# A change to a kernel

A Trainium2 kernel in Tile for eight cores. Each change is traced through the code before it is run; then its result is given, and at the end why.

## The inputs

From the reference program:

~~~python
kernel_name = 'mk_prb_d2_jaxref_r8_00fd4c'
~~~

The reference program's inputs, by name, type and shape, before any split over the cores:

~~~text
L0_attn_query: bfloat16 [2, 512, 256]
L0_attn_w_q: bfloat16 [256, 2048]
L0_attn_b_q: bfloat16 [2048]
L0_attn_w_k: bfloat16 [256, 2048]
L0_attn_b_k: bfloat16 [2048]
L0_attn_w_v: bfloat16 [256, 2048]
L0_attn_b_v: bfloat16 [2048]
L0_attn_w_o: bfloat16 [2048, 256]
L0_attn_b_o: bfloat16 [256]
L0_ffn_sim_matrix: bfloat16 [256, 32]
L0_ffn_gates: bfloat16 [32]
L0_ffn_w_q: bfloat16 [32, 64, 256]
L0_ffn_w_k: bfloat16 [32, 64, 256]
L0_ffn_w_v: bfloat16 [32, 64, 256]
L0_ffn_o_weights: bfloat16 [32, 64, 256]
L1_attn_Wq: bfloat16 [256, 256]
L1_attn_bq: bfloat16 [256]
L1_attn_Wk: bfloat16 [256, 256]
L1_attn_bk: bfloat16 [256]
L1_attn_Wv: bfloat16 [256, 256]
L1_attn_bv: bfloat16 [256]
L1_attn_Wo: bfloat16 [256, 256]
L1_attn_bo: bfloat16 [256]
L1_ffn_gate_weight: bfloat16 [8, 256]
L1_ffn_gate_up_proj: bfloat16 [8, 1024, 256]
L1_ffn_down_proj: bfloat16 [8, 256, 512]
~~~

## The kernel

This version passes the check below. Parts that the changes do not touch are left out, as marked.

~~~python
import math
from contextlib import ExitStack
import ml_dtypes
import numpy as np
import concourse.bass as bass
import concourse.tile as tile
from concourse import mybir
from concourse.libnrt import (
    PhysicalAddress,
    get_dma_mask_from_physical,
    logical_to_physical_core_id,
)
BF = mybir.dt.bfloat16
F32 = mybir.dt.float32
U32 = mybir.dt.uint32
POOL = mybir.EngineType.Pool
ALU = mybir.AluOpType
ACTF = mybir.ActivationFunctionType
AX = mybir.AxisListType
NEG = -1e30
C8 = ("core_a", "core_b", "hbm")
C4 = ("core_b", "hbm")
# ... lines 23 to 35 left out
def _peers(arm):
    base = arm.logical - arm.logical % 8
    res = []
    for r in range(8):
        ph = logical_to_physical_core_id(base + r, arm.node_id_4)
        res.append((PhysicalAddress.from_phys(ph), get_dma_mask_from_physical(arm.pa.phys, ph)))
    return res
def _pick(masks, per):
    taken = 0
    res = [0] * len(masks)
    for k in sorted(range(len(masks)), key=lambda i: bin(masks[i]).count("1")):
        free = [e for e in range(16) if (masks[k] >> e) & 1 and not (taken >> e) & 1][:per]
        assert len(free) == per, (masks, per)
        res[k] = sum(1 << e for e in free)
        taken |= res[k]
    return res
def _consts():
# ... lines 53 to 56 left out
    id32 = (p[:, None] % 32 == np.arange(32)[None, :]).astype(np.float32)
# ... lines 58 to 63 left out
    iota8 = np.tile(np.arange(8, dtype=np.float32)[None, :], (128, 1))
# ... lines 65 to 84 left out
    for r in range(4):
        for n in range(4):
            pos = 128 * n + 32 * r + np.arange(32) - 511
            a = -256.0 * ((-pos) // 256)
            krow[0:3, n // 2, r, :, n % 2, :] = a
            krow[3:6, n // 2, r, :, n % 2, :] = pos - a
    qk = np.stack([qrow.reshape(6, 2048), krow.reshape(6, 2048)], axis=1).astype(ml_dtypes.bfloat16)
    return cb, cf, maske, qk
def kernel(tc, ins, outs):
    nc = tc.nc
    PE, ACT, DVE, GP, SP = nc.tensor, nc.scalar, nc.vector, nc.gpsimd, nc.sync
    ET = mybir.EngineType
    I = ins
# ... lines 98 to 105 left out
    with (
        tc.sbuf_pool(name="sb", bufs=1) as sb,
        tc.sbuf_pool(name="wk", bufs=3) as wk,
        tc.psum_pool(name="psA", bufs=4) as psA,
        tc.psum_pool(name="psB", bufs=2) as psB,
        tc.psum_pool(name="psC", bufs=2) as psC,
        tc.manual_schedule(engines={ET.PE, ET.Activation, ET.DVE, ET.Pool, ET.SP}),
    ):
        def T(shape, dt, name):
            return sb.tile(shape, dt, name=name)
        def two(shape, dt, name):
            return [T(shape, dt, name + "ab"[k]) for k in range(2)]
        recv1 = two([128, 2, 256], BF, "recv1")
        XT = two([128, 8, 2, 64], BF, "XT")
        recvK = two([70, 4, 4, 64], BF, "recvK")
        recvV = two([128, 2, 256], BF, "recvV")
        recv3 = two([128, 4, 256], BF, "recv3")
        recv4 = two([64, 8, 256], BF, "recv4")
        xt = T([128, 4, 256], BF, "xt")
        xr = x[0].rearrange("(n p) c -> p n c", p=128)
# ... lines 126 to 131 left out
        wsb = {}
        for nm in ("q", "k", "v"):
            wsb[nm] = T([128, 2, 512], BF, "w" + nm)
        SP.dma_start(out=wsb["q"][:], in_=I["L0_attn_w_q"].rearrange("(a p) f -> p a f", p=128))
        ACT.dma_start(out=wsb["k"][:], in_=I["L0_attn_w_k"].rearrange("(a p) f -> p a f", p=128))
# ... lines 137 to 143 left out
        gatb = T([128, 32], BF, "gatb")
        SP.dma_start(out=gatb[:], in_=I["L0_ffn_gates"].rearrange("(o e) -> o e", o=1).to_broadcast([128, 32]))
        wo = T([128, 4, 256], BF, "wo")
        SP.dma_start(out=wo[:], in_=I["L0_attn_w_o"].rearrange("(h p) f -> p h f", p=128))
# ... lines 148 to 167 left out
        for t, nm in ((w1k, "Wk"), (w1v, "Wv"), (w1q, "Wq")):
# ... lines 169 to 171 left out
        for k, nm in enumerate(("bq", "bk", "bv")):
# ... lines 173 to 176 left out
        qkv = qk_d[:, 0, :].rearrange("p (g n c) -> p g n c", g=4, n=4)
# ... lines 178 to 186 left out
        id32 = cb[:, 320:352]
        hmk = cb[:, 352:416]
# ... lines 189 to 210 left out
        def ln0_stats(hf):
            for t in (2 * hf, 2 * hf + 1):
                st = wk.tile([128, 6], F32, name="bnst")
                DVE.bn_stats(out=st[:], in_=xt[:, t, :])
                DVE.bn_aggr(out=mv0[:, t, :], in_=st[:])
            ve = T([128, 2], F32, "ve0%d" % hf)
            DVE.tensor_scalar(out=ve[:], in0=mv0[:, 2 * hf:2 * hf + 2, 1], scalar1=1e-5, scalar2=None, op0=ALU.add)
            GP.tensor_tensor(out=rs0[:, 2 * hf:2 * hf + 2], in0=ve[:], in1=mh[:], op=ALU.pow)
        def ln0_norm(hf):
            for t in (2 * hf, 2 * hf + 1):
                DVE.tensor_scalar(out=xnb[:, t, :], in0=xt[:, t, :], scalar1=mv0[:, t, 0:1], scalar2=rs0[:, t:t + 1], op0=ALU.subtract, op1=ALU.mult)
        def ln0_T(hf):
            pt = psB.tile([128, 2, 256], BF, name="tpb", tag="b")
            for a in range(2):
                for t in range(2):
                    PE.transpose(pt[:, a, t * 128:(t + 1) * 128], xnb[:, 2 * hf + t, a * 128:(a + 1) * 128], ident)
            DVE.tensor_copy(out=xnT[:, :, 256 * hf:256 * hf + 256], in_=pt[:])
        bT = T([128, 12], F32, "bT")
        bqs = T([128, 4], F32, "bqs")
        def bias0():
            pb = psC.tile([128, 12], BF, name="pbias", tag="c")
            PE.transpose(pb[:], brow[:], ident[0:12, 0:12])
            DVE.tensor_copy(out=bT[:], in_=pb[:])
            DVE.tensor_scalar(out=bqs[:], in0=bT[:, 0:4], scalar1=SC0, scalar2=None, op0=ALU.mult)
        qT = T([128, 4, 512], BF, "qT")
        kT = T([128, 4, 512], BF, "kT")
        vv = T([128, 4, 512], BF, "vv")
        def qk_proj(h, hf):
            c0 = 256 * hf
            pq = psA.tile([128, 512], F32, name="pq", tag="a")
            for k, nm in enumerate("qk"):
                for a in range(2):
                    PE.matmul(pq[:, 256 * k:256 * k + 256], lhsT=wsb[nm][:, a, h * 128:(h + 1) * 128], rhs=xnT[:, a, c0:c0 + 256], start=a == 0, stop=a == 1)
            ACT.activation(out=qT[:, h, c0:c0 + 256], in_=pq[:, 0:256], func=ACTF.Identity, bias=bqs[:, h:h + 1], scale=SC0)
            ACT.activation(out=kT[:, h, c0:c0 + 256], in_=pq[:, 256:512], func=ACTF.Identity, bias=bT[:, 4 + h:5 + h])
        def v_proj(t):
            pv = psA.tile([128, 512], F32, name="pv", tag="a")
            for a in range(2):
                PE.matmul(pv[:], lhsT=xnT[:, a, t * 128:(t + 1) * 128], rhs=wsb["v"][:, a, :], start=a == 0, stop=a == 1)
            DVE.tensor_copy(out=vv[:, t, :], in_=pv[:])
        OT = two([128, 4, 256], BF, "OT")
        class Unit:
            def mx(self):
                self.nm = wk.tile([128, 1], F32, name="nm", bufs=6)
                DVE.tensor_reduce(out=self.nm[:], in_=self.S[:, 0:self.N], axis=AX.X, op=ALU.max, negate=True)
            def e(self):
                N = self.N
                self.P = wk.tile([128, 512], BF, name="P", bufs=5)
                rsum = wk.tile([128, 1], F32, name="rsum", bufs=6)
                ACT.activation(out=self.P[:, 0:N], in_=self.S[:, 0:N], func=ACTF.Exp, bias=self.nm[:], accum_out=rsum[:])
                self.rr = wk.tile([128, 1], F32, name="rr", bufs=8)
                DVE.reciprocal(out=self.rr[:], in_=rsum[:])
                if self.dc is not None:
                    self.D = wk.tile([128, 32], BF, name="D", bufs=5)
                    DVE.tensor_scalar(out=self.D[:], in0=self.dc, scalar1=self.rr[:], scalar2=None, op0=ALU.mult)
            def evac(self, pp, eng):
                N = self.N
                self.PT = wk.tile([128, 512], BF, name="PT", bufs=4)
                if eng:
                    ACT.copy(out=self.PT[:, 0:N], in_=pp[:, 0:N])
                else:
                    DVE.tensor_copy(out=self.PT[:, 0:N], in_=pp[:, 0:N])
        pos = {}
        class U0(Unit):
            def __init__(self, h, n):
                self.h, self.n, self.N, self.dc = h, n, 128 * (n + 1), None
            def s(self):
                h, n, N = self.h, self.n, self.N
                self.S = psA.tile([128, 512], F32, name="S", tag="a")
                PE.matmul(self.S[:, 0:N], lhsT=qT[:, h, n * 128:(n + 1) * 128], rhs=kT[:, h, 0:N], start=True, stop=True)
                PE.matmul(self.S[:, N - 128:N], lhsT=ident, rhs=maskd, start=False, stop=True, skip_group_check=True)
                self.mx()
            def t(self):
                pp = psB.tile([128, 512], BF, name="pp", tag="b")
                for kb in range(self.n + 1):
                    PE.transpose(pp[:, kb * 128:(kb + 1) * 128], self.P[:, kb * 128:(kb + 1) * 128], ident)
                self.evac(pp, 0)
            def p(self):
                h, n = self.h, self.n
                n2 = n % 2
                if n2 == 0:
                    pos[0] = psC.tile([128, 2, 128], F32, name="po", tag="c")
                    pos[1] = []
                po = pos[0]
                pos[1].append(self.rr)
                for kb in range(n + 1):
                    PE.matmul(po[:, n2, :], lhsT=self.PT[:, kb * 128:(kb + 1) * 128], rhs=vv[:, kb, h * 128:(h + 1) * 128], start=kb == 0, stop=kb == n)
                if n2:
                    self.O = wk.tile([128, 2, 128], BF, name="On", bufs=3)
                    for k in range(2):
                        ACT.activation(out=self.O[:, k, :], in_=po[:, k, :], func=ACTF.Copy, scale=pos[1][k][:])
            def q(self):
                h, n = self.h, self.n
                if n % 2:
                    pt = psB.tile([128, 2, 128], BF, name="pot", tag="b")
                    for k in range(2):
                        PE.transpose(pt[:, k, :], self.O[:, k, :], ident)
                    dst = OT[n // 2][:, h, :].rearrange("p (j n i) -> p n j i", n=2, j=4)
                    src = pt[:].rearrange("p n (j i) -> p n j i", j=4)
                    DVE.tensor_scalar(out=dst, in0=src, scalar1=bT[:, 8 + h:9 + h], scalar2=None, op0=ALU.add)
        wvd = T([128, 2, 64], BF, "wvd")
        wodT = T([128, 2, 64], BF, "wodT")
        wod = T([64, 256], BF, "wod")
        cT = T([64, 128], BF, "cT")
        def gating():
# ... lines 316 to 318 left out
            mr = T([128, 4], F32, "mr")
            DVE.tensor_tensor(out=mr[:], in0=rs0[:], in1=mv0[:, :, 0], op=ALU.mult)
            mrp = T([128, 4, 2], BF, "mrp")
            DVE.tensor_copy(out=mrp[:, :, 0], in_=mr[:])
            DVE.tensor_tensor(out=mrp[:, :, 1], in0=mr[:], in1=mrp[:, :, 0], op=ALU.subtract)
            ps = psC.tile([128, 3, 2], F32, name="psr", tag="c")
# ... lines 325 to 327 left out
            for t in range(4):
                PE.matmul(ps[:, 2, :], lhsT=onesb[:], rhs=mrp[:, t, :], start=t == 0, stop=t == 3)
            yield
            sm = T([128, 2, 33], F32, "sm")
            simf = T([128, 2, 32], F32, "simf")
            GP.tensor_copy(out=simf[:], in_=simb[:])
            DVE.tensor_tensor(out=sm[:, :, 0:32], in0=simb[:], in1=simb[:], op=ALU.mult)
            s3 = T([128, 3], F32, "s3")
            DVE.tensor_reduce(out=s3[:], in_=ps[:], axis=AX.X, op=ALU.add)
            sr = T([128, 2], F32, "sr")
            DVE.tensor_scalar(out=sr[:], in0=s3[:, 0:2], scalar1=s3[:, 2:3], scalar2=None, op0=ALU.subtract)
            DVE.tensor_tensor(out=sm[:, :, 32], in0=sr[:], in1=sr[:], op=ALU.mult)
            srb = T([128, 2, 128], F32, "srb")
            for a in range(2):
                DVE.tensor_scalar(out=srb[:, a, :], in0=onesf[:], scalar1=sr[:, a:a + 1], scalar2=None, op0=ALU.mult)
            pn = psC.tile([128, 72], F32, name="pn", tag="c")
# ... lines 344 to 359 left out
            pr = psC.tile([128, 33], F32, name="prn", tag="c")
# ... lines 361 to 406 left out
            R = T([128, 4], BF, "R")
            DVE.tensor_scalar(out=R[:], in0=rm, scalar1=ec[:], scalar2=None, op0=ALU.mult)
            yield
            for src, dst in ((fv, wvd), (fo, wodT)):
                pw = psC.tile([128, 2, 16, 4], F32, name="pw", tag="c")
# ... lines 412 to 416 left out
            pz = psC.tile([64, 256], BF, name="pz", tag="c")
# ... lines 418 to 426 left out
            pc = psC.tile([64, 128], F32, name="pc", tag="c")
            for a in range(2):
                PE.matmul(pc[:], lhsT=wvd[:, a, :], rhs=xoT[:, a, :, :].rearrange("p n i -> p (n i)"), start=a == 0, stop=a == 1)
            DVE.tensor_copy(out=cT[:], in_=pc[:])
            yield
        guT = T([128, 2, 1024], BF, "guT")
        dpT = T([128, 4, 256], BF, "dpT")
        gwT = T([128, 2, 8], BF, "gwT")
        bT1 = T([64, 12], F32, "bT1")
        def ffn_prep():
            pgw = psC.tile([128, 32], BF, name="pgw", tag="c")
# ... lines 438 to 440 left out
            DVE.tensor_copy(out=gwT[:].rearrange("p a e -> p (a e)"), in_=pgw[:, 0:16])
            DVE.tensor_copy(out=bT1[:], in_=pgw[0:64, 16:28])
            yield
            for a in range(2):
                for hh in range(2):
                    pt = psC.tile([128, 512], BF, name="ptw", tag="c")
                    for t in range(4):
                        PE.transpose(pt[:, t * 128:(t + 1) * 128], gu[:, 4 * hh + t, a * 128:(a + 1) * 128], ident)
                    DVE.tensor_copy(out=guT[:, a, 512 * hh:512 * hh + 512], in_=pt[:])
                    yield
            for t2 in range(2):
                pt = psC.tile([128, 2, 256], BF, name="ptw", tag="c")
                for t in range(2):
                    for a in range(2):
                        PE.transpose(pt[:, t, a * 128:(a + 1) * 128], dpw[:, a, (2 * t2 + t) * 128:(2 * t2 + t + 1) * 128], ident)
                ACT.activation(out=dpT[:, 2 * t2:2 * t2 + 2, :], in_=pt[:], func=ACTF.Copy, scale=0.5)
                yield
        part = two([128, 2, 256], BF, "part")
        xT1 = two([128, 2, 64], BF, "xT1")
        K1 = two([64, 4, 64], BF, "K1")
        V1 = two([64, 256], BF, "V1")
        ysend = two([128, 4, 256], BF, "ysend")
        fin = two([64, 256], BF, "fin")
        x1 = two([64, 256], F32, "x1")
        OTc = two([64, 4, 64], BF, "OTc")
        Dw = two([128, 4, 64], BF, "Dw")
        cc = s1 = s2 = skv = s3 = s4 = None
        stack = ExitStack()
        def open_collective():
            nonlocal cc, s1, s2, skv, s3, s4
            GP.memset(recv4[0][:], 0)
            GP.memset(recv4[1][:], 0)
            cc = stack.enter_context(tc.collective(
                replica_groups=[list(range(8))],
                shared_outs=[t[:] for t in (*recv1, *XT, *recvK, *recvV, *recv3, *recv4)],
                sems=10,
            ))
            s1, s2, skv, s3, s4 = (cc.sems[2 * k:2 * k + 2] for k in range(5))
        def arms():
            for arm in tc.SwitchCoreId([POOL], n=256):
                yield arm.logical % 8, _peers(arm)
        def xfer(peer, mask, sem, pieces):
            d = lambda ap: bass.Dst(ap, rid=peer.rid, pnc=peer.pnc, write_sem=sem.sem)
            if len(pieces) == 1:
                return bass.RemoteDMATransfer(dma_engine_mask=mask, srcs=[pieces[0][0]], dsts=[d(pieces[0][1])], alu_op=0)
            return bass.RemoteDMATransfer(dma_engine_mask=mask, pieces=[([s], [d(t)]) for s, t in pieces], alu_op=0)
        def out_proj(hf):
            pp = psA.tile([128, 2, 256], F32, name="ppart", tag="a")
            for jp in range(2):
                for h in range(4):
                    PE.matmul(pp[:, jp, :], lhsT=OT[hf][:, h, jp * 128:(jp + 1) * 128], rhs=wo[:, h, :], start=h == 0, stop=h == 3)
            ACT.copy(out=part[hf][:], in_=pp[:])
            for me, pr in arms():
                b, m = me - me % 4, me % 4
                ms = _pick([pr[b + k][1] for k in range(4)], 4)
                cc.remote_dma_fused([
                    xfer(pr[b + k][0], ms[k], s1[hf],
                         [(part[hf][64 * (k % 2):64 * (k % 2) + 64, k // 2, :], recv1[hf][64 * (m % 2):64 * (m % 2) + 64, m // 2, :])])
                    for k in range(4)])
            cc.wait_inc(s1[hf], 16, acquire=[recv1[hf][:]])
        def token_chain(hf):
            px = psC.tile([64, 256], F32, name="px", tag="c")
            PE.matmul(px[:], lhsT=onesb[0:1, 0:64], rhs=bo[:, 0, :], start=True, stop=False)
            PE.matmul(px[:], lhsT=cT[:, 64 * hf:64 * hf + 64], rhs=wod[:], start=False, stop=False)
            for r in range(2):
                PE.matmul(px[:], lhsT=id2, rhs=recv1[hf][:, r, :], start=False, stop=r == 1)
            DVE.tensor_tensor(out=x1[hf][:], in0=px[:], in1=xo[hf][:], op=ALU.add)
            st = wk.tile([64, 6], F32, name="bnst1")
            DVE.bn_stats(out=st[:], in_=x1[hf][:])
            mv = T([64, 2], F32, "mv1%d" % hf)
            DVE.bn_aggr(out=mv[:], in_=st[:])
            ve = T([64, 1], F32, "ve1%d" % hf)
            DVE.tensor_scalar(out=ve[:], in0=mv[:, 1:2], scalar1=1e-5, scalar2=None, op0=ALU.add)
            rs = T([64, 1], F32, "rs1%d" % hf)
            GP.tensor_tensor(out=rs[:], in0=ve[:], in1=mh[0:64, 0:1], op=ALU.pow)
            yield
            xh = wk.tile([64, 256], BF, name="xh", bufs=2)
            DVE.tensor_scalar(out=xh[:], in0=x1[hf][:], scalar1=mv[:, 0:1], scalar2=rs[:], op0=ALU.subtract, op1=ALU.mult)
            pt = psC.tile([128, 2, 64], BF, name="pt1", tag="c")
            for a in range(2):
                PE.transpose(pt[:, a, :], xh[:, a * 128:(a + 1) * 128], ident[0:64, 0:64])
            DVE.tensor_copy(out=xT1[hf][:], in_=pt[:])
            xTd = wk.tile([128, 2, 2, 64], BF, name="xTd", bufs=2)
            ACT.copy(out=xTd[:], in_=pt[:].unsqueeze(2).to_broadcast([128, 2, 2, 64]))
            for me, pr in arms():
                ms = _pick([pr[k][1] for k in range(8)], 2)
                cc.remote_dma_fused([xfer(pr[k][0], ms[k], s2[hf], [(xT1[hf][:], XT[hf][:, me, :, :])]) for k in range(8)])
            cc.wait_inc(s2[hf], 16, acquire=[XT[hf][:]])
            pk = psC.tile([128, 4, 64], F32, name="pk1", tag="c")
# ... lines 530 to 532 left out
            pv = psC.tile([64, 256], F32, name="pv1", tag="c")
            for a in range(2):
                PE.matmul(pv[:], lhsT=xT1[hf][:, a, :], rhs=w1v[:, a, :], start=a == 0, stop=a == 1)
            ACT.copy(out=V1[hf][:], in_=pv[:])
            DVE.tensor_tensor(
                out=K1[hf][:], in0=pk[0:64, :, :], in1=bT1[:, 4:8].unsqueeze(2).to_broadcast([64, 4, 64]), op=ALU.add)
            for me, pr in arms():
                b, m = me - me % 4, me % 4
                ms = _pick([pr[b + k][1] for k in range(4)], 4)
                cc.remote_dma_fused([
                    xfer(pr[b + k][0], ms[k], skv[hf],
                         [(K1[hf][:, :, :], recvK[hf][0:64, m, :, :])]
                         + [(V1[hf][32 * n:32 * n + 32, :], recvV[hf][32 * m:32 * m + 32, n, :]) for n in range(2)])
                    for k in range(4)])
            cc.wait_inc(skv[hf], 16, acquire=[recvK[hf][:], recvV[hf][:]])
            yield
            pq = psC.tile([128, 4, 64], F32, name="pq1", tag="c")
            for g in range(4):
                for a in range(2):
                    PE.matmul(pq[:, g, :], lhsT=w1q[:, a, g * 64:g * 64 + 128], rhs=xT1[hf][:, a, :], start=a == 0, stop=a == 1)
            Q1 = wk.tile([64, 4, 64], BF, name="Q1", bufs=2)
            DVE.tensor_tensor(out=Q1[:], in0=pq[0:64, :, :], in1=bT1[:, 0:4].unsqueeze(2).to_broadcast([64, 4, 64]), op=ALU.add)
            for g in range(4):
                (DVE if g < 2 else GP).tensor_tensor(
                    out=Qz[hf][0:64, g, :].rearrange("p (n h i) -> p n h i", n=2, h=4),
                    in0=Q1[:, g, :].rearrange("p (n i) -> p n i", n=2).unsqueeze(2).to_broadcast([64, 2, 4, 32]),
                    in1=blk4.unsqueeze(1).unsqueeze(3).to_broadcast([64, 2, 4, 32]), op=ALU.mult)
            xf = wk.tile([64, 256], F32, name="xf", bufs=2)
            GP.tensor_scalar(out=xf[:], in0=x1[hf][:], scalar1=mv[:, 0:1], scalar2=rs[:], op0=ALU.subtract, op1=ALU.mult)
            xl = wk.tile([64, 256], BF, name="xl", bufs=2)
            GP.tensor_tensor(out=xl[:], in0=xf[:], in1=xh[:], op=ALU.subtract)
            yield
            yield
            pt2 = psC.tile([128, 2, 64], BF, name="pt2", tag="c")
            for a in range(2):
                PE.transpose(pt2[:, a, :], xl[:, a * 128:(a + 1) * 128], ident[0:64, 0:64])
            xTl = wk.tile([128, 2, 2, 64], BF, name="xTl", bufs=2)
            DVE.tensor_copy(out=xTl[:], in_=pt2[:].unsqueeze(2).to_broadcast([128, 2, 2, 64]))
            yield
            pr_ = psC.tile([128, 8], F32, name="prt", tag="c")
            for k, src in enumerate((xTd, xTl)):
                for a in range(2):
                    PE.matmul(pr_[:], lhsT=src[:, a, :, :].rearrange("p d t -> p (d t)"), rhs=gwT[:, a, :], start=k == 0 and a == 0, stop=k == 1 and a == 1)
# ... lines 576 to 583 left out
            DVE.tensor_copy(out=ixf[:], in_=ix[:, 0:2])
            dl = T([128, 1], F32, nm("dl"))
            DVE.tensor_tensor(out=dl[:], in0=mx[:, 1:2], in1=mx[:, 0:1], op=ALU.subtract)
            e2 = T([128, 1], F32, nm("e2"))
            ACT.activation(out=e2[:], in_=dl[:], func=ACTF.Exp)
            yield
            ww = T([128, 2], F32, nm("ww"))
            d2 = T([128, 1], F32, nm("d2"))
            DVE.tensor_scalar(out=d2[:], in0=e2[:], scalar1=1.0, scalar2=None, op0=ALU.add)
            DVE.reciprocal(out=ww[:, 0:1], in_=d2[:])
            DVE.tensor_tensor(out=ww[:, 1:2], in0=e2[:], in1=ww[:, 0:1], op=ALU.mult)
            o1 = T([128, 4, 2], F32, nm("o1"))
            o1f = o1[:].rearrange("p a b -> p (a b)")
            o2 = T([128, 8], F32, nm("o2"))
            DVE.tensor_scalar(out=o1f, in0=iota8, scalar1=ixf[:, 0:1], scalar2=ww[:, 0:1], op0=ALU.is_equal, op1=ALU.mult)
            DVE.tensor_scalar(out=o2[:], in0=iota8, scalar1=ixf[:, 1:2], scalar2=ww[:, 1:2], op0=ALU.is_equal, op1=ALU.mult)
            DVE.tensor_tensor(out=o1f, in0=o1f, in1=o2[:], op=ALU.add)
            os0 = T([128, 4], F32, nm("os0"))
            DVE.tensor_scalar(out=os0[:], in0=o1[:, :, 0], scalar1=par[:, 0:1], scalar2=None, op0=ALU.mult)
            os1 = T([128, 4], F32, nm("os1"))
            DVE.scalar_tensor_tensor(out=os1[:], in0=o1[:, :, 1], scalar=par[:, 1:2], in1=os0[:], op0=ALU.mult, op1=ALU.add)
            for ep in range(4):
                GP.tensor_scalar(out=Dw[hf][:, ep, :], in0=id2, scalar1=os1[:, ep:ep + 1], scalar2=None, op0=ALU.mult)
            yield
        def ffn1(hf):
            hT = wk.tile([128, 4, 512], BF, name="hT", bufs=2)
            for it in range(4):
                pgt = psA.tile([128, 512], F32, name="pgt", tag="a")
                for a in range(2):
                    PE.matmul(pgt[:], lhsT=guT[:, a, it * 128:(it + 1) * 128], rhs=XT[hf][:, :, a, :], start=a == 0, stop=a == 1)
                put = psA.tile([128, 512], F32, name="put", tag="a")
                for a in range(2):
                    PE.matmul(put[:], lhsT=guT[:, a, 512 + it * 128:512 + (it + 1) * 128], rhs=XT[hf][:, :, a, :], start=a == 0, stop=a == 1)
                th = wk.tile([128, 512], BF, name="th", bufs=3)
                ACT.activation(out=th[:], in_=pgt[:], func=ACTF.Tanh, scale=0.5)
                sg = wk.tile([128, 512], BF, name="sg", bufs=3)
                DVE.scalar_tensor_tensor(out=sg[:], in0=th[:], scalar=1.0, in1=pgt[:], op0=ALU.add, op1=ALU.mult)
                DVE.tensor_tensor(out=hT[:, it, :], in0=put[:], in1=sg[:], op=ALU.mult)
                yield
            for rp in range(2):
                py = psA.tile([128, 2, 256], F32, name="py", tag="a")
                for r in range(2):
                    for it in range(4):
                        PE.matmul(py[:, r, :], lhsT=hT[:, it, (2 * rp + r) * 128:(2 * rp + r + 1) * 128], rhs=dpT[:, it, :], start=it == 0, stop=it == 3)
                ACT.copy(out=ysend[hf][:, 2 * rp:2 * rp + 2, :], in_=py[:])
                if rp == 0:
                    yield
            for me, pr in arms():
                ms = _pick([pr[k][1] for k in range(8)], 2)
# ... lines 633 to 636 left out
            cc.wait_inc(s3[hf], 16, acquire=[recv3[hf][:]])
            yield
        class U1(Unit):
            def q(self):
                pass
            def __init__(self, g, n):
                self.g, self.n, self.N, self.dc = g, n, 128 * (n + 1), id32
            def s(self):
                g, n, N = self.g, self.n, self.N
                hf, n2 = n // 2, n % 2
                self.S = psA.tile([128, 512], F32, name="S1", tag="a")
                for k in range(hf + 1):
                    c1 = 256 if k < hf else N
                    PE.matmul(
                        self.S[:, 256 * k:c1].rearrange("p (n r i) -> p n r i", r=4, i=32),
                        lhsT=Qz[hf][:, g, n2 * 128:(n2 + 1) * 128],
                        rhs=recvK[k][:, :, g, 0:(c1 - 256 * k) // 4].rearrange("p r (n i) -> p n r i", i=32),
                        start=True, stop=True)
                PE.matmul(self.S[:, N - 128:N], lhsT=ident, rhs=mask1[:], start=False, stop=True, skip_group_check=True)
                self.mx()
            def t(self):
                pp = psB.tile([128, 512], BF, name="pp1", tag="b")
                for kb in range(self.n + 1):
                    PE.transpose(pp[:, kb * 128:(kb + 1) * 128], self.P[:, kb * 128:(kb + 1) * 128], ident)
                self.evac(pp, self.n % 2)
            def p(self):
                g, n = self.g, self.n
                hf, n2 = n // 2, n % 2
                if n2 == 0:
                    pos[4] = psC.tile([128, 2, 64], F32, name="po1", tag="c")
                    pos[2] = wk.tile([128, 2, 64], BF, name="Om", bufs=3)
                    pos[3] = []
                pos[3].append(self.D)
                for kb in range(n + 1):
                    PE.matmul(pos[4][:, n2, :], lhsT=self.PT[:, kb * 128:(kb + 1) * 128], rhs=recvV[kb // 2][:, kb % 2, g * 64:(g + 1) * 64], start=kb == 0, stop=kb == n)
                if n2:
                    DVE.tensor_tensor(out=pos[2][:], in0=pos[4][:], in1=hmk.unsqueeze(1).to_broadcast([128, 2, 64]), op=ALU.mult)
                    pcm = psC.tile([64, 64], F32, name="pcm", tag="c")
                    for k in range(2):
                        PE.matmul(pcm[:, 32 * k:32 * k + 32], lhsT=pos[2][:, k, :], rhs=pos[3][k][:], start=True, stop=True)
                    ACT.activation(out=OTc[hf][:, g, :], in_=pcm[:], func=ACTF.Identity, bias=bT1[:, 8 + g:9 + g])
        def final(hf):
            pf = psC.tile([64, 256], F32, name="pf", tag="c")
            PE.matmul(pf[:], lhsT=onesb[0:1, 0:64], rhs=bo[:, 1, :], start=True, stop=False)
            for e in range(4):
                PE.matmul(pf[:], lhsT=Dw[hf][:, e, :], rhs=recv3[hf][:, e, :], start=False, stop=False)
            for g in range(4):
                PE.matmul(pf[:], lhsT=OTc[hf][:, g, :], rhs=wo1[:, g, :], start=False, stop=g == 3)
            DVE.tensor_tensor(out=fin[hf][:], in0=pf[:], in1=x1[hf][:], op=ALU.add)
            for me, pr in arms():
                cc.remote_dma_fused([xfer(pr[0][0], pr[0][1], s4[hf], [(fin[hf][:, :], recv4[hf][:, me, :])])])
                if me == 0:
                    cc.wait_inc(s4[hf], 96, acquire=[recv4[hf][:]])
            for n in range(2):
                for a in range(2):
                    SP.dma_start(
                        out=out[a].rearrange("(n j i) c -> n i j c", n=4, j=4)[2 * hf + n],
                        in_=recv4[hf][32 * n:32 * n + 32, 4 * a:4 * a + 4, :])
        ln0_stats(0)
        ln0_stats(1)
        ln0_norm(0)
        ln0_T(0)
        bias0()
        qk_proj(0, 0)
        v_proj(0)
        v_proj(1)
        ln0_norm(1)
        qk_proj(1, 0)
        ln0_T(1)
        units = [U0(h, n) for h in range(4) for n in (0, 1)] + [U0(h, n) for h in range(4) for n in (2, 3)]
        units += [None] * 4
        units += [U1(g, n) for g in range(4) for n in (0, 1)] + [U1(g, n) for g in range(4) for n in (2, 3)]
        tasks = []
        def call(f, *a):
            def g():
                f(*a)
                yield
            return g()
        def qkv_rest():
            qk_proj(2, 0)
            yield
            v_proj(2)
            yield
            qk_proj(3, 0)
            yield
            qk_proj(0, 1)
            yield
            v_proj(3)
            yield
            for h in (1, 2, 3):
                qk_proj(h, 1)
                yield
        at = {
                0: [("qkv", ()), ("gating", ())],
                6: [("open", ())],
                8: [("prep", ())],
                11: [("op", (0,))],
                14: [("tok", (0,))],
                17: [("ffn", (0,))],
                19: [("op", (1,))],
                22: [("tok", (1,))],
                25: [("ffn", (1,))],
                30: [("fin", (0,))],
                40: [("fin", (1,))],
            }
        L = len(units)
        total = L + 4
        def stage(k, nm):
            if 0 <= k < L and units[k] is not None:
                getattr(units[k], nm)()
        r = 0
        while r < total or tasks or r <= max(at):
            stage(r, "s")
            stage(r - 2, "t")
            stage(r - 1, "e")
            stage(r - 3, "p")
            stage(r - 4, "q")
            for f, a in at.get(r, ()):
                fn = dict(qkv=qkv_rest, gating=gating, prep=ffn_prep, op=out_proj, tok=token_chain, ffn=ffn1, fin=final, open=open_collective)[f]
                if f in ("op", "fin", "open"):
                    tasks.append(call(fn, *a))
                else:
                    tasks.append(fn(*a))
            for t in list(tasks):
                try:
# ... lines 762 to 767 left out
~~~

## The check

Each version is built for the chip and then run in the instruction-level simulator with its race detector on. The run must end, and the outputs must be finite and agree with the reference within bounds. A version can fail by a data race, a semaphore race, a deadlock, NaN or inf, wrong values, a read of memory that it has not written, or a refusal by the build. The simulator fills memory that was never written with NaN and refuses most reads of bytes that still belong to an earlier tile. Tile gives a tile its slot at its first write; tiles of one tag take their slots in the order in which the code first writes them, while other ready work may be reordered; a deadlock over slots is found when the kernel is built.

## Change 1, to the kernel above

~~~diff
--- before.py
+++ after.py
@@ -106,9 +106,9 @@
     with (
         tc.sbuf_pool(name="sb", bufs=1) as sb,
         tc.sbuf_pool(name="wk", bufs=3) as wk,
-        tc.psum_pool(name="psA", bufs=4) as psA,
+        tc.psum_pool(name="psA", bufs=3) as psA,
         tc.psum_pool(name="psB", bufs=2) as psB,
-        tc.psum_pool(name="psC", bufs=2) as psC,
+        tc.psum_pool(name="psC", bufs=3) as psC,
         tc.manual_schedule(engines={ET.PE, ET.Activation, ET.DVE, ET.Pool, ET.SP}),
     ):
         def T(shape, dt, name):
@@ -118,7 +118,7 @@
         recv1 = two([128, 2, 256], BF, "recv1")
         XT = two([128, 8, 2, 64], BF, "XT")
         recvK = two([70, 4, 4, 64], BF, "recvK")
-        recvV = two([128, 2, 256], BF, "recvV")
+        recvV = two([128, 2, 4, 65], BF, "recvV")
         recv3 = two([128, 4, 256], BF, "recv3")
         recv4 = two([64, 8, 256], BF, "recv4")
         xt = T([128, 4, 256], BF, "xt")
@@ -234,7 +234,8 @@
             DVE.tensor_scalar(out=bqs[:], in0=bT[:, 0:4], scalar1=SC0, scalar2=None, op0=ALU.mult)
         qT = T([128, 4, 512], BF, "qT")
         kT = T([128, 4, 512], BF, "kT")
-        vv = T([128, 4, 512], BF, "vv")
+        vv = T([128, 4, 4, 129], BF, "vv")
+        GP.memset(vv[:, :, :, 128:129], 1.0)
         def qk_proj(h, hf):
             c0 = 256 * hf
             pq = psA.tile([128, 512], F32, name="pq", tag="a")
@@ -247,7 +248,11 @@
             pv = psA.tile([128, 512], F32, name="pv", tag="a")
             for a in range(2):
                 PE.matmul(pv[:], lhsT=xnT[:, a, t * 128:(t + 1) * 128], rhs=wsb["v"][:, a, :], start=a == 0, stop=a == 1)
-            DVE.tensor_copy(out=vv[:, t, :], in_=pv[:])
+            dst, src = vv[:, t, :, 0:128], pv[:].rearrange("p (h d) -> p h d", h=4)
+            if t % 2:
+                ACT.copy(out=dst, in_=src)
+            else:
+                DVE.tensor_copy(out=dst, in_=src)
         OT = two([128, 4, 256], BF, "OT")
         class Unit:
             def mx(self):
@@ -256,15 +261,9 @@
             def e(self):
                 N = self.N
                 self.P = wk.tile([128, 512], BF, name="P", bufs=5)
-                rsum = wk.tile([128, 1], F32, name="rsum", bufs=6)
-                ACT.activation(out=self.P[:, 0:N], in_=self.S[:, 0:N], func=ACTF.Exp, bias=self.nm[:], accum_out=rsum[:])
-                self.rr = wk.tile([128, 1], F32, name="rr", bufs=8)
-                DVE.reciprocal(out=self.rr[:], in_=rsum[:])
-                if self.dc is not None:
-                    self.D = wk.tile([128, 32], BF, name="D", bufs=5)
-                    DVE.tensor_scalar(out=self.D[:], in0=self.dc, scalar1=self.rr[:], scalar2=None, op0=ALU.mult)
-            def evac(self, pp, eng):
-                N = self.N
+                ACT.activation(out=self.P[:, 0:N], in_=self.S[:, 0:N], func=ACTF.Exp, bias=self.nm[:])
+            def t1(self):
+                N, pp, eng = self.N, self.pp, self.ev
                 self.PT = wk.tile([128, 512], BF, name="PT", bufs=4)
                 if eng:
                     ACT.copy(out=self.PT[:, 0:N], in_=pp[:, 0:N])
@@ -272,33 +271,33 @@
                     DVE.tensor_copy(out=self.PT[:, 0:N], in_=pp[:, 0:N])
         pos = {}
         class U0(Unit):
+            ev = 0
             def __init__(self, h, n):
-                self.h, self.n, self.N, self.dc = h, n, 128 * (n + 1), None
+                self.h, self.n, self.N = h, n, 128 * (n + 1)
             def s(self):
                 h, n, N = self.h, self.n, self.N
                 self.S = psA.tile([128, 512], F32, name="S", tag="a")
                 PE.matmul(self.S[:, 0:N], lhsT=qT[:, h, n * 128:(n + 1) * 128], rhs=kT[:, h, 0:N], start=True, stop=True)
                 PE.matmul(self.S[:, N - 128:N], lhsT=ident, rhs=maskd, start=False, stop=True, skip_group_check=True)
-                self.mx()
-            def t(self):
+            def t0(self):
                 pp = psB.tile([128, 512], BF, name="pp", tag="b")
                 for kb in range(self.n + 1):
                     PE.transpose(pp[:, kb * 128:(kb + 1) * 128], self.P[:, kb * 128:(kb + 1) * 128], ident)
-                self.evac(pp, 0)
+                self.pp = pp
             def p(self):
                 h, n = self.h, self.n
                 n2 = n % 2
                 if n2 == 0:
-                    pos[0] = psC.tile([128, 2, 128], F32, name="po", tag="c")
-                    pos[1] = []
+                    pos[0] = psC.tile([128, 2, 129], F32, name="po", tag="c")
                 po = pos[0]
-                pos[1].append(self.rr)
                 for kb in range(n + 1):
-                    PE.matmul(po[:, n2, :], lhsT=self.PT[:, kb * 128:(kb + 1) * 128], rhs=vv[:, kb, h * 128:(h + 1) * 128], start=kb == 0, stop=kb == n)
+                    PE.matmul(po[:, n2, :], lhsT=self.PT[:, kb * 128:(kb + 1) * 128], rhs=vv[:, kb, h, :], start=kb == 0, stop=kb == n)
                 if n2:
+                    rr = wk.tile([128, 2], F32, name="rr")
+                    DVE.reciprocal(out=rr[:], in_=po[:, :, 128])
                     self.O = wk.tile([128, 2, 128], BF, name="On", bufs=3)
                     for k in range(2):
-                        ACT.activation(out=self.O[:, k, :], in_=po[:, k, :], func=ACTF.Copy, scale=pos[1][k][:])
+                        ACT.activation(out=self.O[:, k, :], in_=po[:, k, 0:128], func=ACTF.Copy, scale=rr[:, k:k + 1])
             def q(self):
                 h, n = self.h, self.n
                 if n % 2:
@@ -307,7 +306,10 @@
                         PE.transpose(pt[:, k, :], self.O[:, k, :], ident)
                     dst = OT[n // 2][:, h, :].rearrange("p (j n i) -> p n j i", n=2, j=4)
                     src = pt[:].rearrange("p n (j i) -> p n j i", j=4)
-                    DVE.tensor_scalar(out=dst, in0=src, scalar1=bT[:, 8 + h:9 + h], scalar2=None, op0=ALU.add)
+                    if h % 2:
+                        ACT.activation(out=dst, in_=src, func=ACTF.Identity, bias=bT[:, 8 + h:9 + h])
+                    else:
+                        DVE.tensor_scalar(out=dst, in0=src, scalar1=bT[:, 8 + h:9 + h], scalar2=None, op0=ALU.add)
         wvd = T([128, 2, 64], BF, "wvd")
         wodT = T([128, 2, 64], BF, "wodT")
         wod = T([64, 256], BF, "wod")
@@ -458,7 +460,9 @@
         part = two([128, 2, 256], BF, "part")
         xT1 = two([128, 2, 64], BF, "xT1")
         K1 = two([64, 4, 64], BF, "K1")
-        V1 = two([64, 256], BF, "V1")
+        V1 = two([64, 4, 65], BF, "V1")
+        for k in range(2):
+            GP.memset(V1[k][:, :, 64:65], 1.0)
         ysend = two([128, 4, 256], BF, "ysend")
         fin = two([64, 256], BF, "fin")
         x1 = two([64, 256], F32, "x1")
@@ -485,7 +489,7 @@
                 return bass.RemoteDMATransfer(dma_engine_mask=mask, srcs=[pieces[0][0]], dsts=[d(pieces[0][1])], alu_op=0)
             return bass.RemoteDMATransfer(dma_engine_mask=mask, pieces=[([s], [d(t)]) for s, t in pieces], alu_op=0)
         def out_proj(hf):
-            pp = psA.tile([128, 2, 256], F32, name="ppart", tag="a")
+            pp = psC.tile([128, 2, 256], F32, name="ppart", tag="c")
             for jp in range(2):
                 for h in range(4):
                     PE.matmul(pp[:, jp, :], lhsT=OT[hf][:, h, jp * 128:(jp + 1) * 128], rhs=wo[:, h, :], start=h == 0, stop=h == 3)
@@ -533,7 +537,7 @@
             pv = psC.tile([64, 256], F32, name="pv1", tag="c")
             for a in range(2):
                 PE.matmul(pv[:], lhsT=xT1[hf][:, a, :], rhs=w1v[:, a, :], start=a == 0, stop=a == 1)
-            ACT.copy(out=V1[hf][:], in_=pv[:])
+            ACT.copy(out=V1[hf][:, :, 0:64], in_=pv[:].rearrange("p (g d) -> p g d", g=4))
             DVE.tensor_tensor(
                 out=K1[hf][:], in0=pk[0:64, :, :], in1=bT1[:, 4:8].unsqueeze(2).to_broadcast([64, 4, 64]), op=ALU.add)
             for me, pr in arms():
@@ -542,7 +546,7 @@
                 cc.remote_dma_fused([
                     xfer(pr[b + k][0], ms[k], skv[hf],
                          [(K1[hf][:, :, :], recvK[hf][0:64, m, :, :])]
-                         + [(V1[hf][32 * n:32 * n + 32, :], recvV[hf][32 * m:32 * m + 32, n, :]) for n in range(2)])
+                         + [(V1[hf][32 * n:32 * n + 32, :, :], recvV[hf][32 * m:32 * m + 32, n, :, :]) for n in range(2)])
                     for k in range(4)])
             cc.wait_inc(skv[hf], 16, acquire=[recvK[hf][:], recvV[hf][:]])
             yield
@@ -611,7 +615,7 @@
                 pgt = psA.tile([128, 512], F32, name="pgt", tag="a")
                 for a in range(2):
                     PE.matmul(pgt[:], lhsT=guT[:, a, it * 128:(it + 1) * 128], rhs=XT[hf][:, :, a, :], start=a == 0, stop=a == 1)
-                put = psA.tile([128, 512], F32, name="put", tag="a")
+                put = psC.tile([128, 512], F32, name="put", tag="c")
                 for a in range(2):
                     PE.matmul(put[:], lhsT=guT[:, a, 512 + it * 128:512 + (it + 1) * 128], rhs=XT[hf][:, :, a, :], start=a == 0, stop=a == 1)
                 th = wk.tile([128, 512], BF, name="th", bufs=3)
@@ -621,7 +625,7 @@
                 DVE.tensor_tensor(out=hT[:, it, :], in0=put[:], in1=sg[:], op=ALU.mult)
                 yield
             for rp in range(2):
-                py = psA.tile([128, 2, 256], F32, name="py", tag="a")
+                py = psC.tile([128, 2, 256], F32, name="py", tag="c")
                 for r in range(2):
                     for it in range(4):
                         PE.matmul(py[:, r, :], lhsT=hT[:, it, (2 * rp + r) * 128:(2 * rp + r + 1) * 128], rhs=dpT[:, it, :], start=it == 0, stop=it == 3)
@@ -637,10 +641,11 @@
             cc.wait_inc(s3[hf], 16, acquire=[recv3[hf][:]])
             yield
         class U1(Unit):
-            def q(self):
-                pass
+            @property
+            def ev(self):
+                return self.n % 2
             def __init__(self, g, n):
-                self.g, self.n, self.N, self.dc = g, n, 128 * (n + 1), id32
+                self.g, self.n, self.N = g, n, 128 * (n + 1)
             def s(self):
                 g, n, N = self.g, self.n, self.N
                 hf, n2 = n // 2, n % 2
@@ -653,28 +658,32 @@
                         rhs=recvK[k][:, :, g, 0:(c1 - 256 * k) // 4].rearrange("p r (n i) -> p n r i", i=32),
                         start=True, stop=True)
                 PE.matmul(self.S[:, N - 128:N], lhsT=ident, rhs=mask1[:], start=False, stop=True, skip_group_check=True)
-                self.mx()
-            def t(self):
+            def t0(self):
                 pp = psB.tile([128, 512], BF, name="pp1", tag="b")
                 for kb in range(self.n + 1):
                     PE.transpose(pp[:, kb * 128:(kb + 1) * 128], self.P[:, kb * 128:(kb + 1) * 128], ident)
-                self.evac(pp, self.n % 2)
+                self.pp = pp
             def p(self):
                 g, n = self.g, self.n
                 hf, n2 = n // 2, n % 2
                 if n2 == 0:
-                    pos[4] = psC.tile([128, 2, 64], F32, name="po1", tag="c")
-                    pos[2] = wk.tile([128, 2, 64], BF, name="Om", bufs=3)
-                    pos[3] = []
-                pos[3].append(self.D)
+                    pos[4] = psC.tile([128, 2, 65], F32, name="po1", tag="c")
+                po = pos[4]
                 for kb in range(n + 1):
-                    PE.matmul(pos[4][:, n2, :], lhsT=self.PT[:, kb * 128:(kb + 1) * 128], rhs=recvV[kb // 2][:, kb % 2, g * 64:(g + 1) * 64], start=kb == 0, stop=kb == n)
+                    PE.matmul(po[:, n2, :], lhsT=self.PT[:, kb * 128:(kb + 1) * 128], rhs=recvV[kb // 2][:, kb % 2, g, :], start=kb == 0, stop=kb == n)
                 if n2:
-                    DVE.tensor_tensor(out=pos[2][:], in0=pos[4][:], in1=hmk.unsqueeze(1).to_broadcast([128, 2, 64]), op=ALU.mult)
-                    pcm = psC.tile([64, 64], F32, name="pcm", tag="c")
+                    rr = wk.tile([128, 2], F32, name="rr1")
+                    DVE.reciprocal(out=rr[:], in_=po[:, :, 64])
+                    self.O = wk.tile([128, 2, 64], BF, name="Om")
                     for k in range(2):
-                        PE.matmul(pcm[:, 32 * k:32 * k + 32], lhsT=pos[2][:, k, :], rhs=pos[3][k][:], start=True, stop=True)
-                    ACT.activation(out=OTc[hf][:, g, :], in_=pcm[:], func=ACTF.Identity, bias=bT1[:, 8 + g:9 + g])
+                        DVE.scalar_tensor_tensor(out=self.O[:, k, :], in0=po[:, k, 0:64], scalar=rr[:, k:k + 1], in1=hmk, op0=ALU.mult, op1=ALU.mult)
+            def q(self):
+                g, n = self.g, self.n
+                if n % 2:
+                    pcm = psB.tile([64, 64], F32, name="pcm", tag="b")
+                    for k in range(2):
+                        PE.matmul(pcm[:, 32 * k:32 * k + 32], lhsT=self.O[:, k, :], rhs=id32, start=True, stop=True)
+                    ACT.activation(out=OTc[n // 2][:, g, :], in_=pcm[:], func=ACTF.Identity, bias=bT1[:, 8 + g:9 + g])
         def final(hf):
             pf = psC.tile([64, 256], F32, name="pf", tag="c")
             PE.matmul(pf[:], lhsT=onesb[0:1, 0:64], rhs=bo[:, 1, :], start=True, stop=False)
@@ -693,16 +702,12 @@
                         out=out[a].rearrange("(n j i) c -> n i j c", n=4, j=4)[2 * hf + n],
                         in_=recv4[hf][32 * n:32 * n + 32, 4 * a:4 * a + 4, :])
         ln0_stats(0)
-        ln0_stats(1)
         ln0_norm(0)
         ln0_T(0)
         bias0()
         qk_proj(0, 0)
-        v_proj(0)
-        v_proj(1)
-        ln0_norm(1)
+        ln0_stats(1)
         qk_proj(1, 0)
-        ln0_T(1)
         units = [U0(h, n) for h in range(4) for n in (0, 1)] + [U0(h, n) for h in range(4) for n in (2, 3)]
         units += [None] * 4
         units += [U1(g, n) for g in range(4) for n in (0, 1)] + [U1(g, n) for g in range(4) for n in (2, 3)]
@@ -713,11 +718,17 @@
                 yield
             return g()
         def qkv_rest():
+            v_proj(0)
+            ln0_norm(1)
+            yield
+            ln0_T(1)
             qk_proj(2, 0)
             yield
+            v_proj(1)
+            yield
+            qk_proj(3, 0)
+            yield
             v_proj(2)
-            yield
-            qk_proj(3, 0)
             yield
             qk_proj(0, 1)
             yield
@@ -727,30 +738,33 @@
                 qk_proj(h, 1)
                 yield
         at = {
-                0: [("qkv", ()), ("gating", ())],
-                6: [("open", ())],
-                8: [("prep", ())],
-                11: [("op", (0,))],
-                14: [("tok", (0,))],
-                17: [("ffn", (0,))],
-                19: [("op", (1,))],
-                22: [("tok", (1,))],
-                25: [("ffn", (1,))],
-                30: [("fin", (0,))],
-                40: [("fin", (1,))],
-            }
+            0: [("qkv", ())],
+            1: [("gating", ())],
+            6: [("open", ())],
+            8: [("prep", ())],
+            12: [("op", (0,))],
+            15: [("tok", (0,))],
+            18: [("ffn", (0,))],
+            21: [("op", (1,))],
+            24: [("tok", (1,))],
+            28: [("ffn", (1,))],
+            31: [("fin", (0,))],
+            42: [("fin", (1,))],
+        }
         L = len(units)
-        total = L + 4
+        total = L + 5
         def stage(k, nm):
             if 0 <= k < L and units[k] is not None:
                 getattr(units[k], nm)()
         r = 0
         while r < total or tasks or r <= max(at):
+            stage(r - 3, "t0")
             stage(r, "s")
-            stage(r - 2, "t")
+            stage(r - 1, "mx")
             stage(r - 1, "e")
-            stage(r - 3, "p")
-            stage(r - 4, "q")
+            stage(r - 3, "t1")
+            stage(r - 4, "p")
+            stage(r - 5, "q")
             for f, a in at.get(r, ()):
                 fn = dict(qkv=qkv_rest, gating=gating, prep=ffn_prep, op=out_proj, tok=token_chain, ffn=ffn1, fin=final, open=open_collective)[f]
                 if f in ("op", "fin", "open"):
~~~

### Trace

1. Inventory of the diff.
 - psA goes from 4 to 3 slots, psC from 2 to 3; psB stays at 2.
 - `recvV` becomes [128,2,4,65]; `vv` becomes [128,4,4,129], with a ones column set on GP.
 - `v_proj` writes 128 of each 129 columns, ACT on odd t.
 - `e` loses `rsum`, `rr` and `D`; `evac` becomes `t1`.
 - U0 `p`: `po` is [128,2,129] and `rr` comes from column 128; U0 `q` uses ACT on odd h.
 - `V1` becomes [64,4,65] with ones; its transfer pieces follow.
 - `ppart`, `put` and `py` move to tag c.
 - U1: `po1` is [128,2,65]; `pcm` and the `OTc` write move from `p` into a new `q`, on tag b.
 - The prologue, `qkv_rest`, the table `at`, `total` and the stage offsets change.

2. Do the banks fit? 3 + 2 + 3 = 8, the Trainium skill's count on its PSUM page. `po` holds 258 × 4 = 1032 bytes, `po1` 520, `pcm` 256, each within 2048. This closes.

3. Who writes the ones? `GP.memset(vv[:, :, :, 128:129], 1.0)` precedes every `v_proj`, which leaves column 128 alone. `GP.memset(V1[k][:, :, 64:65], 1.0)` precedes the send, and `ACT.copy(out=V1[hf][:, :, 0:64]` fills the rest. Each piece carries 4 × 65 × 2 = 520 bytes per partition into an equal span of `recvV`, so column 64 arrives along with the values. `skv` still gets its increments from the same four senders and the wait of 16 is untouched.

4. Is the new normalisation the same sum? Column 128 of `po` is the sum of bf16 P times 1, and `reciprocal` reads it after both n2 groups. The n2 = 1 start clears written-bits for the bank, but the n2 = 0 group is complete by then and its data stays. For U1 the factor moves from `D` to `self.O`; `pcm` contracts over the same partition, so the product agrees. `scalar_tensor_tensor` has one tensor in PSUM and `hmk` in SBUF, which is legal for DVE.

5. Are q, k and v ready? With one resume of each task per round, `qkv_rest` gives v0 at r=0, ln0_T(1) and q2 at 1, v1 at 2, q3 at 3, v2 at 4, the (0,1) projection at 5, v3 at 6, and h=1..3 of half 1 at 7..9. Unit 1 is at `p` in r=5 and needs v0, v1. Unit 4 (h=2) is at `s` in r=4, unit 6 (h=3) in r=6, unit 8 (h=0, n=2) in r=8, unit 10 in r=10. All come later than their projections. `ln0_stats(1)` precedes both `ln0_norm(1)` and gating at r=1. Nothing is missing here.

6. Can slots lock up? S of unit k is taken in round k and freed by `e` in k+1, so two S overlap and the third psA slot serves `pq`, `pv` or `pgt`, freed in their own round. In psB, `pp` is taken by `t0` and freed by `t1` before `q` needs the tag; `q` reads an O made one round earlier. In psC, `po` spans two rounds and holds one slot. `pk1` and `pv1` take the other two, and each is freed by ACT or DVE without waiting for PE to pass that point. `put` in `ffn1` is freed by the `hT` multiply, whose `pgt` and tanh are already queued. No cycle appears in the printed lines; parts of gating are left out.

7. Rings in wk: P (5) lives from k+1 to k+3, PT (4) from k+3 to k+4, On and Om (3) from one `p` to the next round's `q`. Each is shorter than its ring.

8. Now the table against the new offsets. `q` runs at `stage(r - 5, "q")`, before the tasks of a round. `op(0)` at 12 needs unit 7 (h=3, n=1): q at 12, before the tasks. `op(1)` at 21 needs unit 15: q at 20. Both are in time.

9. `tok(0)` from 15 makes recvK/recvV at 16 and Qz at 17; the first U1, unit 8+8+4 = 20, is at `s` in r=20. `tok(1)` from 24 gives the half-1 K/V at 25 and Qz at 26; unit 28 is at `s` in r=28. In time.

10. Is `OTc[0]` complete at `31: [("fin", (0,))]`? Half 0 of U1 is units 20..27, in order (0,0),(0,1),...,(3,0),(3,1). The writes of `OTc[n // 2][:, g, :]` happen in `q` of the odd units: unit 21 (g=0) at r=26, unit 23 (g=1) at 28, unit 25 (g=2) at 30, unit 27 (g=3) at 32. `final(0)` is queued at r=31 through `call`, whose body runs at its first resume. The resume loop follows in the same round; its body is partly left out, but the form is one step per task per round.

11. In the old version that write stood in `p` at r−3, so unit 27 wrote at 30, and fin(0) at 30 ran after the stages. The new `p` of unit 27 is at 31, matching the new entry, but the write itself has moved one stage further, to 32. So in round 31 `PE.matmul(pf[:], lhsT=OTc[hf][:, g, :], rhs=wo1[:, g, :]` with g=3 is issued before anything writes `OTc[0][:, 3, :]`.

12. Does another line write these bytes? `OTc = two([64, 4, 64], BF, "OTc")` is in sb, with one buffer and its own name; no printed memset covers it. Tile orders a read after earlier writes in the code only, and the later ACT write becomes a write that waits for this read. g=0..2 give the tile its slot, so the build need not object. The 64 columns of g=3 hold unwritten bytes on every schedule.

13. The other end: `fin(1)` at 42 needs unit 35, q at 40, and `r <= max(at)` keeps the loop going to 42. Dw[0] is ready at 21, Dw[1] at 30. These close.

14. Forecast: the fault of step 11 is certain on every core and needs no timing. The read of `OTc[0][:, 3, :]` precedes its only write, so a read of never-written memory comes first; with the NaN filling it would spread into `pf` and `fin[0]` next.

Verdict before the run: it reads memory that it has not written, or goes out of bounds (chance of passing: 4 in 100).

### Result

The version read memory that it had not written, or went out of bounds.

~~~text
concourse.bass_interp.WorkerFailure: Worker process crashed during simulation: 1 (exit code 1), 2 (exit code 1), 3 (exit code 1), 4 (exit code 1), 5 (exit code 1), 6 (exit code 1), 7 (exit code 1), 8 (exit code 1)
Worker 1 raised RuntimeError: Attempt to read data for sbuf tensor OTca_236 (id: 81) accessed memory that's uninitialized
(The other workers' errors are in this exception's `raised`, and on stderr.)
~~~

## Trying a fix

Steps 10 to 12 found this fault: `OTca_236` in the message of worker 1 is `OTc[0]`, whose g=3 columns are read by `final(0)` in round 31 and written by `q` of unit 27 only in round 32. The other workers' own errors are not printed.

~~~diff
--- before.py
+++ after.py
@@ -749,5 +749,5 @@
             24: [("tok", (1,))],
             28: [("ffn", (1,))],
-            31: [("fin", (0,))],
+            32: [("fin", (0,))],
             42: [("fin", (1,))],
         }
~~~

In round 32 the stages run before the tasks, so unit 27 writes the last quarter of `OTc[0]` before `final(0)` reads it. `fin(1)` at 42 already follows unit 35's `q` in round 40. New in round 32 is `pf` beside `po1` of unit 28 and `py` of `ffn(1)`, three psC slots; `py` is freed by its ACT copy. The remaining risk is a second fault behind the first, or a slot cycle in left-out lines. Chance of passing: 88 in 100.

The patched version passed the check.

The run confirms that starting `final(0)` at 32, after that round's stages, cures the fault, and that `po1`, `pf` and `py` find their psC slots; the patched version was not run on a chip. One round is the least delay that works, so no more order is added than needed. It gives up only the earlier start of `final(0)`. `fin(1)` at 42 needed no mending.

## Why change 1 failed

The deciding rule is Tile's, as the trace uses it: a read waits only for writes that stand before it in the code. Before the change, the last `OTc[0]` write and `final(0)` shared a round, in which stages run ahead of tasks.

A chip would be harmed too (not run): by the code, `fin[0]` is formed and sent without the fourth group's result, whatever bytes lie there.

The trace in hindsight. The verdict was right. Steps 10 and 11 decided it and hold. Recounted: L = 16 + 4 + 16 = 36, the odd units of half 0 write in rounds 26, 28, 30 and 32, and `po` takes 258 × 4 = 1032 bytes. The message bears out step 12 for the tensor: it names `OTc[0]` as read where nothing had been written. It does not name the columns; that they are those of g=3 follows from the round count, and the one-entry patch bears it out. Step 10 leaned on the partly omitted resume loop, and step 6 on omitted lines of gating; the patched version, which alters only the `fin(0)` entry, shows that the slots and the other orders pass the check. Step 14's spread of NaN into `pf` was not reached, since the read itself was refused.

To carry over. When a software-pipelined loop moves a write into a later stage, recompute the round of the last producing unit for every consumer started from a fixed round table. If the consumer had no round to spare, as here, shifting it by one is not enough when the write moved by two.
